# A change to a kernel

A Trainium2 kernel in raw Bass. Each change is traced through the code before it is run; then its result is given, and at the end why.

## The inputs

From the reference program:

~~~python
kernel_name = 'mk_flamingo_gated_d2_seqx_r4_b6da94'
~~~

The reference program's inputs, by name, type and shape:

~~~text
x: float32 [4, 512, 512]
ctx_2048: float32 [4, 512, 512]
mask_BxSxS2_ff0: float32 [4, 512, 512]
g_xattn: float32 [2]
g_ffn: float32 [2]
L0_ffn_w_r: float32 [512]
L0_ffn_b_r: float32 []
L0_ffn_w1: float32 [512, 2048]
L0_ffn_b1: float32 [2048]
L0_ffn_w2: float32 [2048, 512]
L0_ffn_b2: float32 [512]
L1_xattn_wq: float32 [512, 512]
L1_xattn_bq: float32 [512]
L1_xattn_wk: float32 [512, 512]
L1_xattn_bk: float32 [512]
L1_xattn_wv: float32 [512, 512]
L1_xattn_bv: float32 [512]
L1_xattn_wo: float32 [512, 512]
L1_xattn_bo: float32 [512]
L1_ffn_W1: float32 [2048, 512]
L1_ffn_W2: float32 [512, 2048]
~~~

## The kernel

This version passes the check below. Parts that the changes do not touch are left out, as marked.

~~~python
from contextlib import ExitStack
import concourse.bass as bass
from concourse import mybir
F32 = mybir.dt.float32
BF16 = mybir.dt.bfloat16
I32 = mybir.dt.int32
F32R = mybir.dt.float32r
FP8 = mybir.dt.float8e4
ALU = mybir.AluOpType
ACT = mybir.ActivationFunctionType
AX = mybir.AxisListType
P = 128
# ... lines 13 to 16 left out
ROUND = 1.5 * 2.0 ** 23
RSQRT_SEED = 0x5F3759DF
NEWTON_STEPS = 3
LOWEST = 3.0e38
def rows(ap, b):
    return ap[b].rearrange("(t p) c -> p t c", p=P)
class Link:
    def __init__(self, eng, semaphore, per, b):
        self.eng, self.sem, self.per, self.b, self.count = eng, semaphore, per, b, 0
    def wait(self):
        self.eng.wait_ge(self.sem, self.b * self.per + self.count)
    def __call__(self, ins):
# ... lines 29 to 42 stand in the diff
    link(dve.tensor_scalar(var[:, :], mv[:, :, 1], LN_EPS, None, ALU.add))
    link(dve.tensor_scalar(nr_a[:, :].bitcast(I32), var[:, :].bitcast(I32), 1, None, ALU.logical_shift_right))
    link(dve.tensor_scalar(rstd[:, :].bitcast(I32), nr_a[:, :].bitcast(I32), -1.0, float(RSQRT_SEED),
                           ALU.mult, ALU.add))
    for _ in range(NEWTON_STEPS):
        link(dve.scalar_tensor_tensor(nr_a[:, :], rstd[:, :], -0.5, rstd[:, :], ALU.mult, ALU.mult))
        link(dve.tensor_tensor(nr_b[:, :], nr_a[:, :], var[:, :], ALU.mult))
        link(dve.scalar_tensor_tensor(rstd[:, :], nr_b[:, :], 1.5, rstd[:, :], ALU.add, ALU.mult))
class Shared:
    pass
def gated_decoder(
    nc: bass.Bass, x, ctx_in, mask, g_xattn, g_ffn, w_r, b_r, w1, b1, w2, b2,
    wq, bq, wk, bk, wv, bv, wo, bo, bw1, bw2, x_mid, out,
):
    with ExitStack() as ctx:
        sh = Shared()
        def sb(name, shape, dt=F32):
            return ctx.enter_context(nc.sbuf_tensor(name, shape, dt))
        sh.ident = sb("ident", [P, P])
        sh.ident_b = sb("ident_b", [P, P], BF16)
        sh.ones = sb("ones", [P, P])
        sh.gates = sb("gates", [P, 4])
        sh.psum = [ctx.enter_context(nc.psum_tensor(f"psum{i}", [P, 512], F32)) for i in range(8)]
        sh.psum_b = [t[:, :].bitcast(BF16) for t in sh.psum]
        layer0(nc, sh, x, ctx_in, g_xattn, g_ffn, w_r, b_r, w1, b1, w2, b2, x_mid)
        layer1(nc, sh, x_mid, ctx_in, mask, wq, bq, wk, bk, wv, bv, wo, bo, bw1, bw2, out)
def layer0(nc, sh, x, ctx_in, g_xattn, g_ffn, w_r, b_r, w1, b1, w2, b2, x_mid):
    B, S, C = x.shape
    DF = w1.shape[1]
# ... lines 72 to 135 stand in the diff
        score_psum = sem("score_psum")
# ... lines 137 to 158 stand in the diff
                pool.memset(earlier[:, :, :], 1.0).then_inc(pool_const, 1)
                pool.iota(slot_i[:, :], pattern=[[1, KEEP]], base=0, channel_multiplier=0).then_inc(pool_const, 1)
                pool.wait_ge(pool_const, 5)
                for d in (ident, ident_b):
                    pool.affine_select(out=d[:, :], in_=d[:, :], compare_op=ALU.not_equal, fill=1.0, base=0,
                                       pattern=[[-1, P]], channel_multiplier=1).then_inc(pool_const, 1)
# ... lines 165 to 185 stand in the diff
                act.dma_start(gates[:, 2:4], g_ffn.partition_broadcast(P)).then_inc(gates_loaded, 16)
                act.dma_start(w_r_row[:, :], w_r.partition_broadcast(P)).then_inc(consts_loaded, 16)
                act.dma_start(b_r_col[:, :], b_r.partition_broadcast(P)).then_inc(consts_loaded, 16)
                act.dma_start(b2_row[:, :], b2.partition_broadcast(P)).then_inc(consts_loaded, 16)
                act.dma_start(b1_col[:, :], b1.rearrange("(f p) -> p f", p=P),
# ... lines 191 to 338 stand in the diff
    T = S // P
    CT_ = C // P
    FT = DF // P
    FQ = DF // 512
    HEADS = 16
    HD = C // HEADS
    HPG = P // HD
    GROUPS = HEADS // HPG
    UNITS = GROUPS * HPG * T
    Q_SCALE = float(HD) ** -0.5
    ident, ident_b, ones, psum, psum_b = sh.ident, sh.ident_b, sh.ones, sh.psum, sh.psum_b
    gate_x1, gate_f1 = sh.gates[:, 1:2], sh.gates[:, 3:4]
    with ExitStack() as ctx:
        def sb(name, shape, dt=F32):
            return ctx.enter_context(nc.sbuf_tensor(name, shape, dt))
        def region(name, nbytes):
            sb(name, [P, nbytes // 4])
            return nc.sbuf_base - nbytes
        def at(name, shape, dt, offset):
            return nc.alloc_sbuf_tensor_at(name, shape, dt, offset=offset)
        def sem(name):
            return ctx.enter_context(nc.semaphore(name))
        K = 1024
# ... lines 362 to 383 left out
        x_in = sb("x_in2", [P, T, C])
        m_in = sb("m_in", [P, T, S])
        xres = sb("xres2", [P, T, C])
        xn = sb("xn2", [P, T, C])
        stats = sb("stats2", [P, T, 6])
        mv = sb("mv2", [P, T, 2])
        var = sb("var2", [P, T])
        rstd = sb("rstd2", [P, T])
        nr_a = sb("nr_a2", [P, T])
        nr_b = sb("nr_b2", [P, T])
        held = sb("held", [P, 16])
        amax = sb("amax", [P, T])
        scale = sb("scale", [P, T])
# ... lines 397 to 415 left out
        c_in = at("c_in2", [P, T, C], F32, arena + 16 * K)
        ctxT = at("ctxT2", [P, CT_, S], F32, arena + 24 * K)
# ... lines 418 to 438 left out
        x_loaded = sem("x_loaded2")
        c_loaded = sem("c_loaded2")
        m_loaded = sem("m_loaded")
        chain2 = sem("chain2")
        ctxT_psum = sem("ctxT_psum2")
        ctxT_ready = sem("ctxT_ready2")
# ... lines 445 to 472 left out
        h_psum = sem("h_psum2")
        h_ready = sem("h_ready2")
# ... lines 475 to 479 left out
        out_stored = sem("out_stored")
        LAG = 3
        HALF = 2 * P
        HG = 2 * GROUPS
        UH = UNITS // HG
        STACKS = HPG * 4
        STEPS = UNITS + LAG + T + 3
        def unit(u):
            hg, i = divmod(u, UH)
            return hg, i // 2, 2 * (hg % 2) + i % 2
        LN_LINKS = 2 * T + 3 + 3 * NEWTON_STEPS
# ... lines 491 to 497 stand in the diff
                for i, w in ((2, wq), (3, wo), (0, wk), (1, wv)):
                    sp.dma_start(w_in[i][:, :, :], w.rearrange("(t p) c -> p t c", p=P)).then_inc(setup_loaded[i], 16)
                sp.dma_start(bw_in[0][:, :].rearrange("p (t c) -> p t c", t=FT),
                             bw1.rearrange("(t p) c -> p t c", p=P)).then_inc(setup_loaded[4], 16)
                sp.dma_start(bw_in[1][:, :].rearrange("p (t f) -> p t f", t=CT_),
                             bw2.rearrange("(t p) f -> p t f", p=P)).then_inc(setup_loaded[5], 16)
                sp.dma_start(x_in[:, :, :], rows(x_mid, 0)).then_inc(x_loaded, 16)
                sp.dma_start(m_in[:, :, :], rows(mask, 0)).then_inc(m_loaded, 16)
                def load_context(b):
                    sp.dma_start(c_in[:, :, :], rows(ctx_in, b)).then_inc(c_loaded, 16)
                def stack_keys(b):
                    sp.wait_ge(k_hi_ready, b * CT_ + CT_)
                    sp.wait_ge(k_lo_ready, b * CT_ + CT_)
                    for g, part in enumerate((k_hi, k_lo, k_hi, k_lo)):
                        for r in range(HPG):
                            sp.dma_start(k4[HD * g:HD * (g + 1), r::HPG, :].bitcast(F32),
                                         part[HD * r:HD * (r + 1), :, :].bitcast(F32)).then_inc(k_stacked, 16)
                def stack_queries(b):
                    for half in range(2):
                        sp.wait_ge(q_hi_ready, b * CT_ + 2 * half + 2)
                        sp.wait_ge(q_lo_ready, b * CT_ + 2 * half + 2)
                        for g, part in enumerate((q_hi, q_hi, q_lo, q_lo)):
                            for r in range(HPG):
                                heads = slice(2 * half * HPG + r, 2 * (half + 1) * HPG, HPG)
                                sp.dma_start(q4[HD * g:HD * (g + 1), heads, :].bitcast(F32),
                                             part[HD * r:HD * (r + 1), 2 * half:2 * half + 2, :].bitcast(F32)).then_inc(q_stacked[half], 16)
                sp.wait_ge(setup_done, 1)
# ... lines 525 to 527 left out
                with sp.Fori(0, B - 1) as b:
                    sp.wait_ge(x_used, b * T + T)
                    sp.dma_start(x_in[:, :, :], rows(x_mid, b + 1)).then_inc(x_loaded, 16)
                    sp.wait_ge(av_psum, b * HG + HG - 1)
                    load_context(b + 1)
                    sp.wait_ge(masked_ready, b * UNITS + UNITS)
                    sp.dma_start(m_in[:, :, :], rows(mask, b + 1)).then_inc(m_loaded, 16)
                    stack_keys(b + 1)
                    stack_queries(b + 1)
                    sp.wait_ge(x_done, b * T + T + 1)
                    sp.dma_start(rows(out, b), xres[:, :, :]).then_inc(out_stored, 16)
                sp.wait_ge(x_done, B * T + 1)
                sp.dma_start(rows(out, B - 1), xres[:, :, :]).then_inc(out_stored, 16)
                sp.wait_ge(out_stored, 16 * B + 1)
            @block.scalar
            def _(act):
# ... lines 544 to 549 left out
                for i, dst in enumerate((wqT, woT)):
                    for c in range(CT_):
                        act.wait_ge(wT_psum, i * CT_ + c + 1)
                        act.copy(dst[:, c, :], psum_b[c][:, 0:C]).then_inc(wT_ready, 1)
# ... lines 554 to 572 left out
                def key_highs(b, tiles):
                    for c in tiles:
                        act.wait_ge(k_psum, b * CT_ + c + 1)
                        act.activation(k_hi[:, c, :], psum[4 + c][:, :], ACT.Identity,
                                       bias=bk_col[:, c:c + 1]).then_inc(k_hi_ready, 1)
# ... lines 578 to 584 left out
                def query_highs(b):
                    act.wait_ge(k_stacked, b * 16 * STACKS + 16 * STACKS)
                    for c in range(CT_):
                        act.wait_ge(q_scaled, b * CT_ + c + 1)
                        act.activation(q_hi[:, c, :], xn[:, c, :], ACT.Identity,
                                       bias=bq_col[:, c:c + 1]).then_inc(q_hi_ready, 1)
                def attend(b):
                    for s in range(STEPS):
                        if s < UNITS:
# ... lines 594 to 599 left out
                            act.activation(probs[:, u % 4, :], psum[u % 4][:, :], ACT.Exp, scale=-1.0,
                                           bias=neg_max[:, u:u + 1],
# ... lines 602 to 616 left out
                def hidden(b, t):
                    for f in range(FQ):
# ... lines 619 to 621 left out
                        act.activation(hact[:, t % 2, 512 * f:512 * f + 512], psum[2 + f][:, :], ACT.Silu,
                                       scale=h_unit[:, t:t + 1]).then_inc(h_ready, 1)
# ... lines 624 to 627 left out
                def batch(b, more):
                    attend(b)
                    if more:
                        turned_context(b + 1)
                        key_highs(b + 1, range(2))
                    turned_rows(3 * b + 1)
                    if more:
                        key_highs(b + 1, range(2, CT_))
                    turned_rows(3 * b + 2)
                    if more:
                        act.wait_ge(k_stacked, (b + 2) * 16 * STACKS)
                    hidden(b, 0)
                    hidden(b, 1)
                    hidden_turned(b, 0)
                    hidden(b, 2)
                    hidden_turned(b, 1)
                    hidden(b, 3)
                    if more:
                        query_scales(b + 1)
                        turned_rows(3 * b + 3)
                        query_highs(b + 1)
                    hidden_turned(b, 2)
                    hidden_turned(b, 3)
# ... lines 651 to 659 left out
            def _(pe):
# ... lines 661 to 781 left out
                def up(b, t):
                    for f in range(FQ):
                        if t >= 1:
                            pe.wait_ge(h_ready, (b * T + t - 1) * FQ + f + 1)
                        hold(psum[2 + f])
                        for c in range(CT_):
                            mm = pe.matmul(psum[2 + f][:, :], qxT[:, c, t * P:(t + 1) * P],
                                           bw1T[:, c, 512 * f:512 * f + 512], start=(c == 0), stop=(c == CT_ - 1))
                        mm.then_inc(h_psum, 1)
                def down(b, t):
                    pe.wait_ge(hq_ready, b * T + t + 1)
                    for i in range(2):
                        if t >= 1:
                            pe.wait_ge(hqT_ready, (b * T + t - 1) * 2 + i + 1)
                        for j in range(8):
                            mm = pe.transpose(psum_b[6 + i][:, j * P:(j + 1) * P],
                                              hq[:, t % 2, (8 * i + j) * P:(8 * i + j + 1) * P], ident_b[:, :])
                        mm.then_inc(hqT_psum, 1)
                    pe.wait_ge(hqT_ready, (b * T + t) * 2 + 2)
                    if t >= 2:
                        pe.wait_ge(x_done, b * T + t - 1 + 1)
                    hold(psum[t % 2])
                    for f in range(FT):
                        mm = pe.matmul(psum[t % 2][:, :], hqT[:, t % 2, f, :], bw2T[:, f, :],
                                       start=(f == 0), stop=(f == FT - 1))
                    mm.then_inc(down_psum, 1)
                def batch(b, more):
# ... lines 809 to 854 left out
            def _(dve):
# ... lines 856 to 867 left out
                for i in range(2):
# ... lines 869 to 880 left out
                    for k in range(4):
                        part = bw[:, 2048 * k:2048 * (k + 1)]
# ... lines 883 to 902 left out
                def normed(link, src):
                    layer_norm(dve, link, src)
                    for t in range(T):
                        dve.tensor_scalar(xn[:, t, :], src[:, t, :], mv[:, t, 0:1], rstd[:, t:t + 1],
                                          ALU.subtract, ALU.mult).then_inc(link.sem, 1)
                        link.count += 1
                    link.wait()
# ... lines 910 to 996 left out
                def residual(b, t):
                    dve.wait_ge(down_psum, b * T + t + 1)
                    dve.scalar_tensor_tensor(xres[:, t, :], psum[t % 2][:, :], gscale[:, t:t + 1], xres[:, t, :],
                                             ALU.mult, ALU.add).then_inc(x_done, 1)
                def batch(b, more):
# ... lines 1002 to 1052 left out
def kernel(**inputs):
# ... lines 1054 to 1064 left out
    shape = tuple(inputs['x'].shape)
    x_mid = nc.dram_tensor("x_mid_dram", shape, _mybir.dt.float32, kind="Internal").ap()
# ... lines 1067 to 1070 left out
~~~

## The check

Each version is built for the chip and then run in the instruction-level simulator with its race detector on. The run must end, and the outputs must be finite and agree with the reference within bounds. A version can fail by a data race, a semaphore race, a deadlock, NaN or inf, wrong values, a read of memory that it has not written, or a refusal by the build. The simulator fills memory that was never written with NaN and refuses most reads of bytes that still belong to an earlier tile.

## Change 1, to the kernel above

~~~diff
--- before.py
+++ after.py
@@ -29,14 +29,14 @@
         ins.then_inc(self.sem, 1)
         self.count += 1
         self.wait()
-def layer_norm_of(dve, link, src, stats, mv, var, rstd, nr_a, nr_b):
-    tiles = src.shape[1]
-    for t in range(tiles):
+def layer_norm_stats(dve, link, src, stats):
+    for t in range(src.shape[1]):
         dve.bn_stats(stats[:, t, :], src[:, t, :]).then_inc(link.sem, 1)
         link.count += 1
+def layer_norm_root(dve, link, stats, mv, var, rstd, nr_a, nr_b):
     link.wait()
     dve.memset(nr_b[:, :], 0.0)
-    for t in range(tiles):
+    for t in range(stats.shape[1]):
         dve.bn_aggr(mv[:, t, :], stats[:, t, :]).then_inc(link.sem, 1)
         link.count += 1
     link.wait()
@@ -72,64 +72,98 @@
     T = S // P
     CT_ = C // P
     FT = DF // P
+    PAIRS = FT // 2
     KEEP = S // 2
     JT = KEEP // P
     SIG_SCALE = float(S) ** -0.5
+    assert B == CT_
     ident, ident_b, ones, gates, psum = sh.ident, sh.ident_b, sh.ones, sh.gates, sh.psum
     gate_x0, gate_f0 = gates[:, 0:1], gates[:, 2:3]
     with ExitStack() as ctx:
         def sb(name, shape, dt=F32):
             return ctx.enter_context(nc.sbuf_tensor(name, shape, dt))
+        def region(name, nbytes):
+            sb(name, [P, nbytes // 4])
+            return nc.sbuf_base - nbytes
+        def at(name, shape, dt, offset):
+            return nc.alloc_sbuf_tensor_at(name, shape, dt, offset=offset)
         def sem(name):
             return ctx.enter_context(nc.semaphore(name))
-        slot_i = sb("slot_i", [P, KEEP], I32)
+        K = 1024
+        w1_lo_at = region("w1_lo_at", 32 * K)
+        w2_at = region("w2_at", 32 * K)
+        ctxT_at = region("ctxT_at", 16 * K)
+        sig_at = region("sig_at", 16 * K)
+        rank_at = region("rank_at", 6 * K)
         slot = sb("slot", [P, KEEP])
         earlier = sb("earlier", [P, T, S], BF16)
         w_r_row = sb("w_r_row", [P, C])
         b_r_col = sb("b_r_col", [P, 1])
         b1_col = sb("b1_col", [P, FT])
         b2_row = sb("b2_row", [P, C])
-        w1_sb = sb("w1_sb", [P, CT_, DF])
-        w2_sb = sb("w2_sb", [P, FT, C])
-        x_in = sb("x_in", [P, T, C])
-        c_in = sb("c_in", [P, T, C])
-        xres = sb("xres", [P, T, C])
+        w1_hi = sb("w1_hi", [P, CT_, DF], F32R)
+        w1_raw = at("w1_raw", [P, CT_, DF], F32, w1_lo_at)
+        w1_lo = at("w1_lo", [P, CT_, DF], F32R, w1_lo_at)
+        w2_sb = at("w2_sb", [P, FT, C], F32, w2_at)
+        xres = sb("xres", [P, B, T, C])
         xn = sb("xn", [P, T, C])
-        ctxT = sb("ctxT", [P, CT_, S])
+        xn_hi = sb("xn_hi", [P, T, C], F32R)
+        xn_lo = sb("xn_lo", [P, T, C], F32R)
         stats = sb("stats", [P, T, 6])
         mv = sb("mv", [P, T, 2])
         var = sb("var", [P, T])
         rstd = sb("rstd", [P, T])
         nr_a = sb("nr_a", [P, T])
         nr_b = sb("nr_b", [P, T])
-        arena0 = sb("arena0", [P, 10240])
-        sig = arena0[:, 0:2048].rearrange("p (t n) -> p t n", t=T)
-        xselT = arena0[:, 0:1024].rearrange("p (c j) -> p c j", c=CT_)
-        osel = arena0[:, 1024:2048].rearrange("p (j c) -> p j c", j=JT)
-        onehot = arena0[:, 2048:3072].rearrange("p (t j) -> p t j", t=T)
-        onehotT = arena0[:, 3072:4096].rearrange("p (j s) -> p j s", j=JT)
-        hT = arena0[:, 4096:8192].rearrange("p (f j) -> p f j", f=FT)
-        score_row = arena0[:, 8192:8704]
-        rank_a = arena0[:, 8704:9216]
-        rank_b = arena0[:, 9216:9728]
-        prod = arena0[:, 9728:10240]
+        c_in = at("c_in", [P, T, C], F32, w2_at)
+        c_hi = at("c_hi", [P, T, C], F32R, w2_at + 8 * K)
+        c_lo = at("c_lo", [P, T, C], F32R, w2_at + 16 * K)
+        ctxT_hi = at("ctxT_hi", [P, CT_, S], F32R, ctxT_at)
+        ctxT_lo = at("ctxT_lo", [P, CT_, S], F32R, ctxT_at + 8 * K)
+        sig_hi = at("sig_hi", [P, CT_, C], F32R, sig_at)
+        sig = at("sig", [P, CT_, C], F32, sig_at + 8 * K)
+        sig_lo = at("sig_lo", [P, CT_, C], F32R, sig_at + 8 * K)
+        slot_i = at("slot_i", [P, KEEP], I32, rank_at)
+        score_row = at("score_row", [P, S], F32, rank_at)
+        rank_a = at("rank_a", [P, S], F32, rank_at + 2 * K)
+        rank_b = at("rank_b", [P, S], F32, rank_at + 4 * K)
+        onehot = sb("onehot", [P, T, KEEP], F32R)
+        xselT_hi = at("xselT_hi", [P, CT_, KEEP], F32R, ctxT_at)
+        xselT_lo = at("xselT_lo", [P, CT_, KEEP], F32R, ctxT_at + 4 * K)
+        onehotT = at("onehotT", [P, JT, S], F32R, ctxT_at + 8 * K)
+        RING = 8
+        hT = at("hT", [P, RING, KEEP], F32, sig_at)
+        osel_hi = at("osel_hi", [P, JT, C], F32R, sig_at + 8 * K)
+        osel = at("osel", [P, JT, C], F32, sig_at + 12 * K)
+        osel_lo = at("osel_lo", [P, JT, C], F32R, sig_at + 12 * K)
         score = sb("score", [P, T])
         score_b = sb("score_b", [P, T])
         rank = sb("rank", [P, T])
+        primer = sb("primer", [P, 2])
         pool_const = sem("pool_const")
         consts_loaded = sem("consts_loaded")
         gates_loaded = sem("gates_loaded")
         w1_loaded = sem("w1_loaded")
+        w1_hi_ready = sem("w1_hi_ready")
+        w1_lo_ready = sem("w1_lo_ready")
         w2_loaded = sem("w2_loaded")
         x_loaded = sem("x_loaded")
         c_loaded = sem("c_loaded")
-        chain0 = sem("chain0")
+        chain_a = sem("chain_a")
+        chain_b = sem("chain_b")
         gates_ready = sem("gates_ready")
         xn_ready = sem("xn_ready")
+        xn_hi_ready = sem("xn_hi_ready")
+        xn_lo_ready = sem("xn_lo_ready")
+        c_hi_ready = sem("c_hi_ready")
+        c_lo_ready = sem("c_lo_ready")
         ctxT_psum = sem("ctxT_psum")
-        ctxT_ready = sem("ctxT_ready")
+        ctxT_hi_ready = sem("ctxT_hi_ready")
+        ctxT_lo_ready = sem("ctxT_lo_ready")
         sig_psum = sem("sig_psum")
         sig_ready = sem("sig_ready")
+        sig_hi_ready = sem("sig_hi_ready")
+        sig_lo_ready = sem("sig_lo_ready")
         xattn_psum = sem("xattn_psum")
         x1_ready = sem("x1_ready")
         score_ready = sem("score_ready")
@@ -137,22 +171,26 @@
         score_row_ready = sem("score_row_ready")
         onehot_ready = sem("onehot_ready")
         xsel_psum = sem("xsel_psum")
-        xsel_ready = sem("xsel_ready")
+        xsel_hi_ready = sem("xsel_hi_ready")
+        xsel_lo_ready = sem("xsel_lo_ready")
         onehotT_psum = sem("onehotT_psum")
         onehotT_ready = sem("onehotT_ready")
         h_psum = sem("h_psum")
         h_ready = sem("h_ready")
         osel_psum = sem("osel_psum")
         osel_ready = sem("osel_ready")
+        osel_hi_ready = sem("osel_hi_ready")
+        osel_lo_ready = sem("osel_lo_ready")
         ffn_psum = sem("ffn_psum")
         x2_ready = sem("x2_ready")
         x2_stored = sem("x2_stored")
-        def layer_norm(dve, link, src):
-            layer_norm_of(dve, link, src, stats, mv, var, rstd, nr_a, nr_b)
-        CHAIN0 = 2 * (2 * T + 3 + 3 * NEWTON_STEPS) + 3 * T
+        LN_LINKS = 2 * T + 3 + 3 * NEWTON_STEPS
+        CHAIN_A = LN_LINKS
+        CHAIN_B = LN_LINKS + 3 * T
         with nc.Block() as block:
             @block.gpsimd
             def _(pool):
+                pool.dma_start(w1_raw[:, 0, :], w1[0:P, :]).then_inc(w1_loaded, 16)
                 pool.memset(ident[:, :], 0.0).then_inc(pool_const, 1)
                 pool.memset(ident_b[:, :], 0.0).then_inc(pool_const, 1)
                 pool.memset(ones[:, :], 1.0).then_inc(pool_const, 1)
@@ -165,21 +203,36 @@
                 pool.affine_select(out=earlier[:, :, :], in_=earlier[:, :, :], compare_op=ALU.is_gt, fill=0.0, base=0,
                                    pattern=[[P, T], [-1, S]], channel_multiplier=1).then_inc(pool_const, 1)
                 pool.tensor_copy(slot[:, :], slot_i[:, :]).then_inc(pool_const, 1)
+                def batch(b, more):
+                    for t in range(T):
+                        pool.wait_ge(c_hi_ready, b * T + t + 1)
+                        pool.tensor_tensor(c_lo[:, t, :], c_in[:, t, :], c_hi[:, t, :].bitcast(F32),
+                                           ALU.subtract).then_inc(c_lo_ready, 1)
+                    pool.wait_ge(w1_hi_ready, b + 1)
+                    if more:
+                        pool.dma_start(w1_raw[:, b + 1, :], w1[(b + 1) * P:(b + 2) * P, :]).then_inc(w1_loaded, 16)
+                    pool.tensor_tensor(w1_lo[:, b, :], w1_raw[:, b, :], w1_hi[:, b, :].bitcast(F32),
+                                       ALU.subtract).then_inc(w1_lo_ready, 1)
+                for b in range(B):
+                    batch(b, b < B - 1)
             @block.sync
             def _(sp):
-                sp.dma_start(x_in[:, :, :], rows(x, 0)).then_inc(x_loaded, 16)
+                sp.dma_start(xres[:, 0, :, :], rows(x, 0)).then_inc(x_loaded, 16)
                 sp.dma_start(c_in[:, :, :], rows(ctx_in, 0)).then_inc(c_loaded, 16)
-                sp.dma_start(w1_sb[:, :, :], w1.rearrange("(c p) f -> p c f", p=P)).then_inc(w1_loaded, 16)
+                def next_inputs(b):
+                    sp.wait_ge(xn_ready, b * T + T)
+                    sp.dma_start(xres[:, b + 1, :, :], rows(x, b + 1)).then_inc(x_loaded, 16)
+                    sp.wait_ge(ctxT_psum, b * CT_ + CT_)
+                    sp.wait_ge(c_lo_ready, b * T + T)
+                    sp.dma_start(c_in[:, :, :], rows(ctx_in, b + 1)).then_inc(c_loaded, 16)
+                with sp.Fori(0, B - 1) as b:
+                    next_inputs(b)
+                sp.wait_ge(sig_psum, B * CT_)
                 sp.dma_start(w2_sb[:, :, :], w2.rearrange("(f p) c -> p f c", p=P)).then_inc(w2_loaded, 16)
-                with sp.Fori(0, B - 1) as b:
-                    sp.wait_ge(x1_ready, b * T + T)
-                    sp.dma_start(x_in[:, :, :], rows(x, b + 1)).then_inc(x_loaded, 16)
-                    sp.dma_start(c_in[:, :, :], rows(ctx_in, b + 1)).then_inc(c_loaded, 16)
-                    sp.wait_ge(x2_ready, b * T + T + 1)
-                    sp.dma_start(rows(x_mid, b), xres[:, :, :]).then_inc(x2_stored, 16)
-                sp.wait_ge(x2_ready, B * T + 1)
-                sp.dma_start(rows(x_mid, B - 1), xres[:, :, :]).then_inc(x2_stored, 16)
-                sp.wait_ge(x2_stored, 16 * B + 1)
+                with sp.Fori(0, B) as b:
+                    sp.wait_ge(x2_ready, b * T + T)
+                    sp.dma_start(rows(x_mid, b), xres[:, b, :, :]).then_inc(x2_stored, 16)
+                sp.wait_ge(x2_stored, 16 * B)
             @block.scalar
             def _(act):
                 act.dma_start(gates[:, 0:2], g_xattn.partition_broadcast(P)).then_inc(gates_loaded, 16)
@@ -191,148 +244,287 @@
                               allow_slow_non_contiguous=True).then_inc(consts_loaded, 16)
                 act.wait_ge(gates_loaded, 32)
                 act.activation(gates[:, :], gates[:, :], ACT.Tanh).then_inc(gates_ready, 1)
-                act.wait_ge(consts_loaded, 64)
-                with act.Fori(0, B) as b:
+                def context_highs(b):
+                    act.wait_ge(c_loaded, b * 16 + 16)
+                    for t in range(T):
+                        act.copy(c_hi[:, t, :], c_in[:, t, :]).then_inc(c_hi_ready, 1)
+                def normed_highs(n):
+                    for t in range(T):
+                        act.wait_ge(xn_ready, n * T + t + 1)
+                        act.copy(xn_hi[:, t, :], xn[:, t, :]).then_inc(xn_hi_ready, 1)
+                def sigmoid(b, n):
+                    act.wait_ge(sig_psum, b * CT_ + n + 1)
+                    act.activation(sig[:, n, :], psum[n][:, :], ACT.Sigmoid, scale=SIG_SCALE).then_inc(sig_ready, 1)
+                    act.wait_ge(sig_ready, b * CT_ + n + 1)
+                    act.copy(sig_hi[:, n, :], sig[:, n, :]).then_inc(sig_hi_ready, 1)
+                def cross_attend(b, more):
+                    sigmoid(b, 0)
                     for c in range(CT_):
                         act.wait_ge(ctxT_psum, b * CT_ + c + 1)
-                        act.copy(ctxT[:, c, :], psum[4 + c][:, :]).then_inc(ctxT_ready, 1)
-                    for n in range(T):
-                        act.wait_ge(sig_psum, b * T + n + 1)
-                        act.activation(sig[:, n, :], psum[n][:, :], ACT.Sigmoid, scale=SIG_SCALE).then_inc(sig_ready, 1)
+                        act.copy(ctxT_hi[:, c, :], psum[4 + c][:, :]).then_inc(ctxT_hi_ready, 1)
+                    for n in range(1, CT_):
+                        sigmoid(b, n)
+                    if more:
+                        context_highs(b + 1)
+                        normed_highs(b + 1)
+                    act.wait_ge(w1_loaded, b * 16 + 16)
+                    act.copy(w1_hi[:, b, :], w1_raw[:, b, :]).then_inc(w1_hi_ready, 1)
+                context_highs(0)
+                normed_highs(0)
+                with act.Fori(0, B - 1) as b:
+                    cross_attend(b, True)
+                cross_attend(B - 1, False)
+                def spread_scores(b):
                     act.wait_ge(score_psum, b + 1)
-                    act.copy(score_row, psum[0][:, :]).then_inc(score_row_ready, 1)
+                    act.copy(score_row[:, :], psum[4][:, :]).then_inc(score_row_ready, 1)
+                def gathered_lows(b):
+                    for i in range(2):
+                        act.wait_ge(xsel_psum, b * 4 + 2 * i + 2)
+                        act.copy(xselT_lo[:, 2 * i:2 * i + 2, :], psum[5 + 2 * i][:, :]).then_inc(xsel_lo_ready, 1)
+                def turned_onehot(b):
                     for j in range(JT):
                         act.wait_ge(onehotT_psum, b * JT + j + 1)
-                        act.copy(onehotT[:, j, :], psum[3 + j][:, :]).then_inc(onehotT_ready, 1)
-                    for f in range(FT):
-                        if f % 2 == 0:
-                            act.wait_ge(h_psum, b * (FT // 2) + f // 2 + 1)
-                        bank = psum[(5, 6, 7, 0)[f // 2 % 4]]
-                        act.activation(hT[:, f, :], bank[:, KEEP * (f % 2):KEEP * (f % 2 + 1)], ACT.Gelu_apprx_tanh,
-                                       bias=b1_col[:, f:f + 1]).then_inc(h_ready, 1)
+                        act.copy(onehotT[:, j, :], psum[(3, 0)[j]][:, :]).then_inc(onehotT_ready, 1)
+                def gelu(b, pair):
+                    act.wait_ge(h_psum, b * PAIRS + pair + 1)
+                    for i in range(2):
+                        f = 2 * pair + i
+                        act.activation(hT[:, f % RING, :], psum[2 + pair % 2][:, KEEP * i:KEEP * (i + 1)],
+                                       ACT.Gelu_apprx_tanh, bias=b1_col[:, f:f + 1]).then_inc(h_ready, 1)
+                def feed_forward(b, more):
+                    for pair in range(1, PAIRS):
+                        gelu(b, pair)
+                        if more and pair == 2:
+                            normed_highs(b + B + 1)
+                        if more and pair == 3:
+                            spread_scores(b + 1)
+                    if more:
+                        gathered_lows(b + 1)
+                    for j in range(JT):
+                        act.wait_ge(osel_ready, b * JT + j + 1)
+                        act.copy(osel_hi[:, j, :], osel[:, j, :]).then_inc(osel_hi_ready, 1)
+                    if more:
+                        gelu(b + 1, 0)
+                        turned_onehot(b + 1)
+                normed_highs(B)
+                spread_scores(0)
+                act.wait_ge(consts_loaded, 64)
+                gathered_lows(0)
+                gelu(0, 0)
+                turned_onehot(0)
+                with act.Fori(0, B - 1) as b:
+                    feed_forward(b, True)
+                feed_forward(B - 1, False)
             @block.tensor
             def _(pe):
+                def three(dst, left, right, start, stop):
+                    (l_hi, l_lo), (r_hi, r_lo) = left, right
+                    pe.matmul(dst, l_hi, r_hi, start=start, stop=False)
+                    pe.matmul(dst, l_hi, r_lo, start=False, stop=False)
+                    return pe.matmul(dst, l_lo, r_hi, start=False, stop=stop)
+                def cross_attend(b):
+                    pe.wait_ge(xn_lo_ready, b * T + T)
+                    pe.wait_ge(c_lo_ready, b * T + T)
+                    for n in range(CT_):
+                        for t in range(T):
+                            mm = three(psum[n][:, :], [p[:, t, n * P:(n + 1) * P] for p in (xn_hi, xn_lo)],
+                                       [p[:, t, :] for p in (c_hi, c_lo)], t == 0, t == T - 1)
+                        mm.then_inc(sig_psum, 1)
+                        if n == 0:
+                            pe.wait_ge(x1_ready, b * T + 1)
+                            for c in range(CT_):
+                                for t in range(T):
+                                    mm = pe.transpose(psum[4 + c][:, t * P:(t + 1) * P], c_in[:, t, c * P:(c + 1) * P],
+                                                      ident[:, :])
+                                mm.then_inc(ctxT_psum, 1)
+                    pe.wait_ge(ctxT_lo_ready, b * CT_ + CT_)
+                    for n in range(CT_):
+                        pe.wait_ge(sig_lo_ready, b * CT_ + n + 1)
+                        for v in range(T):
+                            mm = three(psum[4 + v][:, :], [p[:, n, v * P:(v + 1) * P] for p in (ctxT_hi, ctxT_lo)],
+                                       [p[:, n, :] for p in (sig_hi, sig_lo)], n == 0, n == CT_ - 1)
+                            if n == CT_ - 1:
+                                mm.then_inc(xattn_psum, 1)
                 pe.wait_ge(pool_const, 8)
                 with pe.Fori(0, B) as b:
-                    pe.wait_ge(c_loaded, b * 16 + 16)
-                    pe.wait_ge(x2_ready, b * T + 1)
-                    for c in range(CT_):
-                        for t in range(T):
-                            mm = pe.transpose(psum[4 + c][:, t * P:(t + 1) * P], c_in[:, t, c * P:(c + 1) * P], ident[:, :])
-                        mm.then_inc(ctxT_psum, 1)
-                    pe.wait_ge(xn_ready, b * 2 * T + T)
-                    for n in range(T):
-                        for t in range(T):
-                            mm = pe.matmul(psum[n][:, :], xn[:, t, n * P:(n + 1) * P], c_in[:, t, :],
-                                           start=(t == 0), stop=(t == T - 1))
-                        mm.then_inc(sig_psum, 1)
-                    pe.wait_ge(ctxT_ready, b * CT_ + CT_)
-                    pe.wait_ge(sig_ready, b * T + T)
-                    for v in range(T):
-                        for n in range(CT_):
-                            mm = pe.matmul(psum[4 + v][:, :], ctxT[:, n, v * P:(v + 1) * P], sig[:, n, :],
-                                           start=(n == 0), stop=(n == CT_ - 1))
-                        mm.then_inc(xattn_psum, 1)
+                    cross_attend(b)
+                def spread_scores(b):
                     pe.wait_ge(score_ready, b + 1)
                     for t in range(T):
-                        mm = pe.transpose(psum[0][:, t * P:(t + 1) * P], score_b[:, t:t + 1].to_broadcast([P, P]), ident[:, :])
+                        mm = pe.transpose(psum[4][:, t * P:(t + 1) * P], score_b[:, t:t + 1].to_broadcast([P, P]), ident[:, :])
                     mm.then_inc(score_psum, 1)
+                def gather(b):
+                    pe.wait_ge(score_row_ready, b + 1)
                     pe.wait_ge(onehot_ready, b * T + T)
-                    for c in range(CT_):
-                        dst = psum[1 + c // 2][:, KEEP * (c % 2):KEEP * (c % 2 + 1)]
-                        for t in range(T):
-                            mm = pe.matmul(dst, xn[:, t, c * P:(c + 1) * P], onehot[:, t, :],
-                                           start=(t == 0), stop=(t == T - 1))
-                        mm.then_inc(xsel_psum, 1)
+                    pe.wait_ge(xn_lo_ready, (b + B) * T + T)
+                    for i in range(2):
+                        for k, part in enumerate((xn_hi, xn_lo)):
+                            for c in (2 * i, 2 * i + 1):
+                                for t in range(T):
+                                    mm = pe.matmul(psum[4 + 2 * i + k][:, KEEP * (c % 2):KEEP * (c % 2 + 1)],
+                                                   part[:, t, c * P:(c + 1) * P], onehot[:, t, :],
+                                                   start=(t == 0), stop=(t == T - 1))
+                            mm.then_inc(xsel_psum, 1)
+                def turn_onehot(b):
                     for j in range(JT):
                         for t in range(T):
-                            mm = pe.transpose(psum[3 + j][:, t * P:(t + 1) * P], onehot[:, t, j * P:(j + 1) * P], ident[:, :])
+                            mm = pe.transpose(psum[(3, 0)[j]][:, t * P:(t + 1) * P],
+                                              onehot[:, t, j * P:(j + 1) * P].bitcast(F32), ident[:, :])
                         mm.then_inc(onehotT_psum, 1)
-                    def up(pair):
-                        if pair >= 4:
-                            pe.wait_ge(h_ready, b * FT + 2 * (pair - 3))
-                        bank = psum[(5, 6, 7, 0)[pair % 4]]
-                        for f in (2 * pair, 2 * pair + 1):
-                            for c in range(CT_):
-                                mm = pe.matmul(bank[:, KEEP * (f % 2):KEEP * (f % 2 + 1)], w1_sb[:, c, f * P:(f + 1) * P],
-                                               xselT[:, c, :], start=(c == 0), stop=(c == CT_ - 1))
-                        mm.then_inc(h_psum, 1)
-                    def down(pair):
-                        pe.wait_ge(h_ready, b * FT + 2 * pair + 2)
-                        for f in (2 * pair, 2 * pair + 1):
-                            for j in range(JT):
-                                mm = pe.matmul(psum[1 + j][:, :], hT[:, f, j * P:(j + 1) * P], w2_sb[:, f, :],
-                                               start=(f == 0), stop=(f == FT - 1))
-                                if f == FT - 1:
-                                    mm.then_inc(osel_psum, 1)
-                    pe.wait_ge(xsel_ready, b * 2 + 2)
-                    pe.wait_ge(w1_loaded, 16)
-                    pe.wait_ge(score_row_ready, b + 1)
-                    for pair in range(FT // 2):
+                def up(pair):
+                    for i in range(2):
+                        f = 2 * pair + i
+                        for c in range(CT_):
+                            mm = three(psum[2 + pair % 2][:, KEEP * i:KEEP * (i + 1)],
+                                       [p[:, c, f * P:(f + 1) * P] for p in (w1_hi, w1_lo)],
+                                       [p[:, c, :] for p in (xselT_hi, xselT_lo)], c == 0, c == CT_ - 1)
+                    mm.then_inc(h_psum, 1)
+                def down(b, pair):
+                    pe.wait_ge(h_ready, b * FT + 2 * pair + 2)
+                    for f in (2 * pair, 2 * pair + 1):
+                        for j in range(JT):
+                            mm = pe.matmul(psum[j][:, :], hT[:, f % RING, j * P:(j + 1) * P], w2_sb[:, f, :],
+                                           start=(f == 0), stop=(f == FT - 1))
+                            if f == FT - 1:
+                                mm.then_inc(osel_psum, 1)
+                def feed_forward(b, more):
+                    pe.wait_ge(onehotT_ready, b * JT + JT)
+                    for pair in range(1, PAIRS):
                         up(pair)
-                        if pair == 1:
-                            pe.wait_ge(w2_loaded, 16)
-                        if pair >= 1:
-                            down(pair - 1)
-                    down(FT // 2 - 1)
-                    pe.wait_ge(onehotT_ready, b * JT + JT)
-                    pe.wait_ge(osel_ready, b * JT + JT)
+                        down(b, pair - 1)
+                        if more and pair == 3:
+                            spread_scores(b + 1)
+                    if more:
+                        gather(b + 1)
+                    down(b, PAIRS - 1)
+                    if more:
+                        pe.wait_ge(xsel_hi_ready, b * 2 + 4)
+                        pe.wait_ge(xsel_lo_ready, b * 2 + 4)
+                        up(0)
+                    pe.wait_ge(osel_lo_ready, b * JT + JT)
                     for t in range(T):
                         for j in range(JT):
-                            mm = pe.matmul(psum[3 + t][:, :], onehotT[:, j, t * P:(t + 1) * P], osel[:, j, :],
-                                           start=(j == 0), stop=(j == JT - 1))
+                            for part in (osel_hi, osel_lo):
+                                mm = pe.matmul(psum[4 + t][:, :], onehotT[:, j, t * P:(t + 1) * P], part[:, j, :],
+                                               start=(j == 0 and part is osel_hi),
+                                               stop=(j == JT - 1 and part is osel_lo))
                         mm.then_inc(ffn_psum, 1)
+                    if more:
+                        turn_onehot(b + 1)
+                spread_scores(0)
+                gather(0)
+                turn_onehot(0)
+                pe.wait_ge(xsel_hi_ready, 2)
+                pe.wait_ge(xsel_lo_ready, 2)
+                pe.wait_ge(w1_lo_ready, CT_)
+                up(0)
+                pe.wait_ge(w2_loaded, 16)
+                with pe.Fori(0, B - 1) as b:
+                    feed_forward(b, True)
+                feed_forward(B - 1, False)
             @block.vector
             def _(dve):
-                dve.wait_ge(pool_const, 9)
+                def token_stats(link, b):
+                    layer_norm_stats(dve, link, xres[:, b, :, :], stats)
+                def normed(link, b):
+                    layer_norm_root(dve, link, stats, mv, var, rstd, nr_a, nr_b)
+                    for t in range(T):
+                        dve.tensor_scalar(xn[:, t, :], xres[:, b, t, :], mv[:, t, 0:1], rstd[:, t:t + 1],
+                                          ALU.subtract, ALU.mult).then_inc(xn_ready, 1)
+                def normed_lows(n):
+                    for t in range(T):
+                        dve.wait_ge(xn_hi_ready, n * T + t + 1)
+                        dve.tensor_tensor(xn_lo[:, t, :], xn[:, t, :], xn_hi[:, t, :].bitcast(F32),
+                                          ALU.subtract).then_inc(xn_lo_ready, 1)
+                def sig_low(b, n):
+                    dve.wait_ge(sig_hi_ready, b * CT_ + n + 1)
+                    dve.tensor_tensor(sig_lo[:, n, :], sig[:, n, :], sig_hi[:, n, :].bitcast(F32),
+                                      ALU.subtract).then_inc(sig_lo_ready, 1)
+                def residual(b):
+                    for t in range(T):
+                        dve.wait_ge(xattn_psum, b * T + t + 1)
+                        dve.scalar_tensor_tensor(xres[:, b, t, :], psum[4 + t][:, :], gate_x0, xres[:, b, t, :],
+                                                 ALU.mult, ALU.add).then_inc(x1_ready, 1)
+                def cross_attend(b, more):
+                    link = Link(dve, chain_a, CHAIN_A, b + 1)
+                    if more:
+                        dve.wait_ge(x_loaded, b * 16 + 32)
+                        token_stats(link, b + 1)
+                    sig_low(b, 0)
+                    for c in range(CT_):
+                        dve.wait_ge(ctxT_hi_ready, b * CT_ + c + 1)
+                        dve.tensor_tensor(ctxT_lo[:, c, :], psum[4 + c][:, :], ctxT_hi[:, c, :].bitcast(F32),
+                                          ALU.subtract).then_inc(ctxT_lo_ready, 1)
+                    sig_low(b, 1)
+                    if more:
+                        normed(link, b + 1)
+                    for n in range(2, CT_):
+                        sig_low(b, n)
+                    if more:
+                        normed_lows(b + 1)
+                        residual(b)
+                dve.memset(primer[:, 0:1], 0.0).then_inc(x1_ready, 1)
+                link = Link(dve, chain_a, CHAIN_A, 0)
+                dve.wait_ge(x_loaded, 16)
+                token_stats(link, 0)
+                normed(link, 0)
+                normed_lows(0)
                 dve.wait_ge(gates_ready, 1)
-                dve.wait_ge(consts_loaded, 64)
-                dve.memset(nr_a[:, :], 0.0).then_inc(x2_ready, 1)
-                dve.memset(nr_b[:, :], 0.0).then_inc(x2_stored, 1)
-                dve.wait_ge(x2_ready, 1)
-                dve.wait_ge(x2_stored, 1)
-                with dve.Fori(0, B) as b:
-                    link = Link(dve, chain0, CHAIN0, b)
-                    dve.wait_ge(x_loaded, b * 16 + 16)
-                    layer_norm(dve, link, x_in)
-                    for t in range(T):
-                        dve.tensor_scalar(xn[:, t, :], x_in[:, t, :], mv[:, t, 0:1], rstd[:, t:t + 1],
-                                          ALU.subtract, ALU.mult).then_inc(xn_ready, 1)
-                    dve.wait_ge(x2_stored, b * 16 + 1)
-                    for t in range(T):
-                        dve.wait_ge(xattn_psum, b * T + t + 1)
-                        dve.scalar_tensor_tensor(xres[:, t, :], psum[4 + t][:, :], gate_x0, x_in[:, t, :],
-                                                 ALU.mult, ALU.add).then_inc(x1_ready, 1)
-                    dve.wait_ge(x1_ready, b * T + T)
-                    layer_norm(dve, link, xres)
-                    for t in range(T):
-                        dve.tensor_scalar(xn[:, t, :], xres[:, t, :], mv[:, t, 0:1], rstd[:, t:t + 1],
-                                          ALU.subtract, ALU.mult).then_inc(xn_ready, 1)
-                    for t in range(T):
-                        dve.wait_ge(xn_ready, b * 2 * T + T + t + 1)
-                        link(dve.tensor_tensor_reduce(prod, xn[:, t, :], w_r_row[:, :], 1.0, 0.0, ALU.mult, ALU.add,
+                with dve.Fori(0, B - 1) as b:
+                    cross_attend(b, True)
+                cross_attend(B - 1, False)
+                def route(link, b):
+                    token_stats(link, b)
+                    normed(link, b)
+                    for t in range(T):
+                        dve.wait_ge(xn_ready, (b + B) * T + t + 1)
+                        link(dve.tensor_tensor_reduce(rank_a[:, :], xn[:, t, :], w_r_row[:, :], 1.0, 0.0, ALU.mult, ALU.add,
                                                       score[:, t:t + 1]))
                     dve.tensor_scalar(score_b[:, :], score[:, :], b_r_col[:, 0:1], None, ALU.add).then_inc(score_ready, 1)
+                    normed_lows(b + B)
+                def assign_slots(link, b):
                     dve.wait_ge(score_row_ready, b + 1)
                     dve.wait_ge(score_ready, b + 1)
                     for t in range(T):
-                        link(dve.scalar_tensor_tensor(rank_a, score_row, score_b[:, t:t + 1], earlier[:, t, :],
+                        link(dve.scalar_tensor_tensor(rank_a[:, :], score_row[:, :], score_b[:, t:t + 1], earlier[:, t, :],
                                                       ALU.is_equal, ALU.mult))
-                        link(dve.scalar_tensor_tensor(rank_b, score_row, score_b[:, t:t + 1], rank_a,
+                        link(dve.scalar_tensor_tensor(rank_b[:, :], score_row[:, :], score_b[:, t:t + 1], rank_a[:, :],
                                                       ALU.is_gt, ALU.add, accum_out=rank[:, t:t + 1]))
                         dve.tensor_scalar(onehot[:, t, :], slot[:, :], rank[:, t:t + 1], None,
                                           ALU.is_equal).then_inc(onehot_ready, 1)
+                def gathered_highs(b):
                     for i in range(2):
-                        dve.wait_ge(xsel_psum, b * CT_ + 2 * i + 2)
-                        dve.tensor_copy(xselT[:, 2 * i:2 * i + 2, :], psum[1 + i][:, :]).then_inc(xsel_ready, 1)
+                        dve.wait_ge(xsel_psum, b * 4 + 2 * i + 1)
+                        dve.tensor_copy(xselT_hi[:, 2 * i:2 * i + 2, :], psum[4 + 2 * i][:, :]).then_inc(xsel_hi_ready, 1)
+                def feed_forward(b, more):
+                    link = Link(dve, chain_b, CHAIN_B, b + 1)
+                    if more:
+                        route(link, b + 1)
+                        dve.wait_ge(onehotT_psum, b * JT + JT)
+                        assign_slots(link, b + 1)
+                        assert link.count == CHAIN_B
+                        gathered_highs(b + 1)
                     for j in range(JT):
                         dve.wait_ge(osel_psum, b * JT + j + 1)
-                        dve.tensor_tensor(osel[:, j, :], psum[1 + j][:, :], b2_row[:, :], ALU.add).then_inc(osel_ready, 1)
+                        dve.tensor_tensor(osel[:, j, :], psum[j][:, :], b2_row[:, :], ALU.add).then_inc(osel_ready, 1)
+                    for j in range(JT):
+                        dve.wait_ge(osel_hi_ready, b * JT + j + 1)
+                        dve.tensor_tensor(osel_lo[:, j, :], osel[:, j, :], osel_hi[:, j, :].bitcast(F32),
+                                          ALU.subtract).then_inc(osel_lo_ready, 1)
                     for t in range(T):
                         dve.wait_ge(ffn_psum, b * T + t + 1)
-                        dve.scalar_tensor_tensor(xres[:, t, :], psum[3 + t][:, :], gate_f0, xres[:, t, :],
+                        dve.scalar_tensor_tensor(xres[:, b, t, :], psum[4 + t][:, :], gate_f0, xres[:, b, t, :],
                                                  ALU.mult, ALU.add).then_inc(x2_ready, 1)
-                    assert link.count == CHAIN0
+                link = Link(dve, chain_b, CHAIN_B, 0)
+                dve.wait_ge(pool_const, 9)
+                dve.wait_ge(consts_loaded, 64)
+                route(link, 0)
+                residual(B - 1)
+                assign_slots(link, 0)
+                gathered_highs(0)
+                with dve.Fori(0, B - 1) as b:
+                    feed_forward(b, True)
+                feed_forward(B - 1, False)
 def layer1(nc, sh, x_mid, ctx_in, mask, wq, bq, wk, bk, wv, bv, wo, bo, bw1, bw2, out):
     B, S, C = x_mid.shape
     DF = bw1.shape[0]
@@ -491,7 +683,8 @@
         Q_LINKS = LN_LINKS + T + 3 + T
         CHAIN2 = Q_LINKS + HG + 3 + T + 1 + 2 * T + LN_LINKS + T + 4 + T + 5 * T
         def layer_norm(dve, link, src):
-            layer_norm_of(dve, link, src, stats, mv, var, rstd, nr_a, nr_b)
+            layer_norm_stats(dve, link, src, stats)
+            layer_norm_root(dve, link, stats, mv, var, rstd, nr_a, nr_b)
         with nc.Block() as block:
             @block.sync
             def _(sp):
~~~

### Trace

1. The hunks, in order.
 - `layer_norm_of` is split into `layer_norm_stats` and `layer_norm_root`.
 - Layer 0 allocation: regions `w1_lo_at`, `w2_at`, `ctxT_at`, `sig_at`, `rank_at`; hi/lo F32R pairs; `xres` for all batches; `onehot` of its own; an 8-slot `hT`; new semaphores; chains `chain_a` and `chain_b`.
 - Pool: loads `w1_raw` a chunk at a time, makes `c_lo` and `w1_lo`.
 - SP: `next_inputs`, then the `w2_sb` load, then the stores.
 - ACT: `cross_attend`, then `feed_forward`, with hi copies.
 - PE: `three`, `cross_attend`, then `spread_scores`, `gather`, `turn_onehot`, `up`, `down`. Banks 0-7 are reassigned; scores move to bank 4.
 - DVE: two phases, with `residual(B - 1)` placed between `route(link, 0)` and `assign_slots(link, 0)`.
 - Layer 1: `layer_norm` calls the two halves in turn.

2. Shapes: C = S = 512 fits one bank and the `[P, T, S]` layouts, so T = 4 and CT_ = 4; the new assert makes B = 4. A DF of 2048 gives FT = 16 and PAIRS = 8. KEEP = 256, JT = 2.

3. Space. The regions are 102 KiB. `slot` 1, `earlier` 4, `w_r_row` and `b2_row` 4, `w1_hi` 32, `xres` 32, three `xn` buffers 24, `onehot` 4: with the regions 203 KiB = 207872 bytes. Shared tensors add 512+256+512+16 = 1296. Small ones: 4+64+96+32+16*4+16*3+8 = 316. The sum is 209484, against about 208 KiB = 212992 in the Trainium skill's page "SBUF — State Buffer". Padding every small tensor to 32 bytes adds a few hundred bytes. It fits.

4. Aliases in phase one. `w2_sb` covers `c_in`, `c_hi` and `c_lo`. SP waits `sig_psum` for 16, which comes from the last matmul of n = 3, b = 3, after the `c_in` transposes in PE order. `c_lo_ready`, waited by PE, covers the Pool and ACT reads. `w1_lo` overwrites `w1_raw` in place after `w1_hi_ready`, which ACT raises after its own read. Closed.

5. Can `c_in` of b+1 land early? SP waits `ctxT_psum` b*4+4 and `c_lo_ready` b*4+4. The sig matmuls read only `c_hi` and `c_lo`. `context_highs(b + 1)` rewrites `c_hi` only after `sigmoid(b, 3)`, so after `sig_psum` b*4+4; Pool rewrites `c_lo` after that `c_hi_ready`. The same chain protects `xn_hi` and `xn_lo`. No overlap.

6. Banks in phase one. `psum[n]` for b = 1: `xn_lo_ready` 8 follows `normed_highs(1)`, itself after `sigmoid(0, 3)`. `psum[4 + c]` for b = 1: PE waits `x1_ready` 5, meaning the primer plus four residual steps of batch 0. For b = 3 the wait is 13, covering `residual(2)`. The xattn matmuls of b = 3 then leave results in banks 4 to 7 for `residual(3)`.

7. Progress in phase one. At b = 0 DVE waits `x_loaded` 32, and SP issues that load after `xn_ready` 4, which was raised before the loop. ACT's `normed_highs(1)` needs `normed` on DVE, placed after `sig_low(0, 1)`; ACT made that high earlier. Pool's `w1_hi_ready` 1 comes from the end of ACT's b = 0. There is no cycle. DVE's last trip, `cross_attend(B - 1, False)`, omits `residual`.

8. Phase boundary on DVE, in order: `route(link, 0)`, `residual(B - 1)`, `assign_slots(link, 0)`. Inside `route`, the `score_b` write carries `.then_inc(score_ready, 1)`, followed by `normed_lows(b + B)`. Only after those does `residual(3)` read `psum[4 + t]`, beginning with bank 4.

9. Phase boundary on PE: after `cross_attend(3)` comes `spread_scores(0)`, whose lines are `pe.wait_ge(score_ready, b + 1)` and `pe.transpose(psum[4][:, t * P:(t + 1) * P], ...)`. What holds this write until `residual(3)` has read bank 4? `score_ready` 1 is raised before `normed_lows` and the residual. `x1_ready` is waited by PE only inside `cross_attend`, at most for 13, not for 17. No other wait lies between.

10. Could the residual be ordered indirectly? DVE in `normed_lows(4)` waits `xn_hi_ready` 17 to 20, from ACT's `normed_highs(B)`, independent of PE's spread. ACT's `spread_scores(0)` only waits `score_psum` 1. `gather(0)` does wait `onehot_ready`, raised after the residual, but it comes after the transposes have been issued. So the PE write of bank 4 and the DVE read `psum[4][:, :]` in `residual(3)` are unordered. After `score_b`, DVE still has four 512-column subtractions to do, while PE has four transposes ready, so the overwrite is likely to precede the read; then token tile 0 of batch 3 would add scores instead of attention. ACT's copy of `psum[4]` into `score_row` is also unordered with that DVE read. The skill page "PSUM — Partial Sum Buffer" states that a matmul write and an engine read of one bank and quadrant must be kept apart by a semaphore.

11. Steady state of the same pair. `spread_scores(1)` within `feed_forward(0)` waits `score_ready` 2, raised by `route(1)`; bank 4 was last read by `gathered_highs(0)`, earlier on DVE, and by nothing on ACT since `score_row` 0. For b = 1, the ffn residual of batch 0 also precedes `route(2)`. Ordered there, so the fault belongs to the boundary only.

12. Remaining phase two. `gather` raises `xsel_psum` 1..4 over banks 4, 5, 6, 7; DVE waits 1 and 3 for banks 4 and 6, ACT 2 and 4 for banks 5 and 7. `up(2)` reuses bank 2 after `down(0)` waited `h_ready` 4. `hT` slot 0 is rewritten by `gelu` of pair 4 after `up(4)`, itself after `down(0)`. `turn_onehot(1)` writes banks 3 and 0: the former was emptied by `gelu` of pair 7, the latter by osel before `osel_lo_ready`. `slot_i` is freed by `pool_const` 9 before `route(0)`. CHAIN_B: 20 + 4 + 8 = 32 = LN_LINKS + 3T.

13. Weighing. Allocation, chains and progress hold in the printed lines. The one fault is the bank 4 transpose of `spread_scores(0)` against the bank 4 read of `residual(B - 1)`; no semaphore orders them on any schedule. The expected failure is a reported data race, ahead of the wrong values it would also give.

Verdict before the run: it fails with a data race (chance of passing: 4 in 100).

### Result

The version failed with a data race.

~~~text
PsumBankConflict: PSUM bank conflict (core 0): PE WRITE(psum4) and the earlier DVE READ(psum4) both use PSUM bank 4, partitions 0-31, and nothing orders them: the earlier instruction is DVE instruction #200 and engine PE is only synchronized with DVE instructions through #195.
Prior Instruction I-1578 : DVE TensorScalarPtr wait:S[xattn_psum]>=13 out=[dt.float32@xres_set+6144:[[8192, 128], [1, 512]]] in=[dt.float32@psum4_set:[[512, 128], [1, 512]], dt.float32@gates_set:[[4, 128], [1, 1]], dt.float32@xres_set+6144:[[8192, 128], [1, 512]]] op0=AluOpType.mult reverse0=False op1=AluOpType.add reverse1=False apply_transpose=False is_tensor_scalar_addr=False is_scalar_tensor_tensor=True is_tensor_tensor_scan=False negate_second_output=False  update:S[x1_ready]++1
Current Instruction I-618 :  PE Matmult wait:S[score_ready]>=1 out=[dt.float32@psum4_set:[[512, 128], [1, 128]]] in=[dt.float32@ident_set:[[128, 128], [1, 128]], dt.float32@score_b_set:[[4, 128], [0, 128]]] start_tensor_calc=True stop_tensor_calc=True is_transpose=True tile_size=(128, 128) tile_position=(0, 0) 
~~~

## Trying a fix

Steps 9 and 10 found it: `score_ready` 1 releases I-618, the PE write of `psum4`, while DVE #200, I-1578 with `xattn_psum` 13, still reads it in `residual(B - 1)`. PE is synchronized only through #195. It needs a wait for `x1_ready` 17.

~~~diff
--- before.py
+++ after.py
@@ -412,4 +412,5 @@
                     if more:
                         turn_onehot(b + 1)
+                pe.wait_ge(x1_ready, B * T + 1)
                 spread_scores(0)
                 gather(0)
~~~

The primer and sixteen residual steps raise `x1_ready` to B * T + 1 = 17, so the wait covers all four reads before bank 4 is rewritten. Those residuals need only `xattn_psum` 16, already issued by PE, and `normed_highs(B)`, which ACT reaches without this transpose, so no cycle arises. No space is added. A later fault hidden by the early stop, or the F32R accuracy, remains the main risk. Chance of passing: 86 in 100.

The patched version passed the check.

The run confirms that the added wait orders the four `residual(B - 1)` reads before `spread_scores(0)`; the patched version was not run on a chip. It cures the fault. Bank 4 alone needs `x1_ready` 14; 17 also holds the transposes behind the last three residual steps, which read banks 5 to 7. The forecast's "need only" is false: besides `xattn_psum` 16 and `normed_highs(B)`, DVE first waits `pool_const` 9 and `consts_loaded` 64, neither of which depends on the transpose.

## Why change 1 failed

The deciding rule, from the message and the Trainium skill's page "PSUM — Partial Sum Buffer", is that accesses by two engines to one bank and quadrant need ordering. The old kernel transposed scores into bank 0, and DVE raised `score_ready` only after its residual reads. The fault is real on a chip too: a transpose that comes early would replace the attention sum, and one that overlaps the read would raise `PSUM_COLLISION` (not run).

The trace in hindsight. The prediction was right, and steps 8 to 10 decided it. Two side statements are false. Step 12 says "after `down(0)` waited `h_ready` 4"; `b * FT + 2 * pair + 2` gives 2 for batch 0, pair 0, which still covers bank 2. Step 5 says "The sig matmuls read only `c_hi` and `c_lo`"; they also read `xn_hi` and `xn_lo`, which the same step then covers. Step 2's shapes hold: the message supports T = 4, C = 512 and B = 4, while DF = 2048 stands in the printed inputs. The ACT copy against the DVE read in step 10 belongs to the same fault; in the patched version the copy follows the PE transposes, which now follow that read. The pass bears out the space, chain and progress closures, the last two for the simulator only.

To carry over. When a loop is split into phases and a bank is reused at the boundary, check that some wait, direct or through another engine, orders the new write after the last read of the old contents. A semaphore raised before a tail read that was moved behind it does not do so.
